# A change to a kernel

A Trainium2 kernel in raw Bass. Each change is traced through the code before it is run; then its result is given, and at the end why.

## The inputs

From the reference program:

~~~python
kernel_name = 'mk_adaln_d1_jaxref_r4_bd4b18'
~~~

The reference program's inputs, by name, type and shape:

~~~text
L0_attn_x: float32 [8, 1024, 256]
L0_attn_A: float32 [256, 256]
L0_attn_B: float32 [256, 256]
L0_attn_C: float32 [256, 256]
L0_attn_gamma: float32 [256]
L0_attn_beta: float32 [256]
L0_ffn_wf: float32 [256, 256]
L0_ffn_uf: float32 [256, 256]
L0_ffn_bf: float32 [256]
L0_ffn_wi: float32 [256, 256]
L0_ffn_ui: float32 [256, 256]
L0_ffn_bi: float32 [256]
L0_ffn_wc: float32 [256, 256]
L0_ffn_uc: float32 [256, 256]
L0_ffn_bc: float32 [256]
L0_ffn_wo: float32 [256, 256]
L0_ffn_uo: float32 [256, 256]
L0_ffn_bo: float32 [256]
L0_ffn_in_c: float32 [256]
L0_c: float32 [8, 256]
L0_wmod: float32 [256, 1536]
~~~

## The kernel

This version passes the check below. Parts that the changes do not touch are left out, as marked.

~~~python
import concourse.bass as bass
from concourse import mybir
from contextlib import ExitStack
class At:
    def __init__(self, i, c):
        self.i, self.c = i, c
    def lin(self, k, c0=0):
        c = k * self.c + c0
        return c if isinstance(self.i, int) else self.i * (2 * k) + c
    def half(self, k, back, c0=0):
        c = k * ((self.c - back) // 2) + c0
        return c if isinstance(self.i, int) else self.i * k + c
def adaln_kernel(nc, x, A, B, C, gamma, beta, wf, uf, bf, wi, ui, bi, wc, uc, bc, wo, uo, bo, in_c, cond, wmod, out):
    f32 = mybir.dt.float32
    f32r = mybir.dt.float32r
    i32 = mybir.dt.int32
    ALU = mybir.AluOpType
    ACT = mybir.ActivationFunctionType
    AX = mybir.AxisListType
    P = 128
    NB, S, D = x.shape
    K = P // NB
    L = S // K
    H = D // P
    SKIP = 16
    PAIRS = L // 2
    SP0 = SKIP // 2
    RP1 = PAIRS - SP0
    W = 2 * D
    EPS = 1e-5
    TOL = 2.0 ** -18
    R1LAG = 5
    UNITS1 = PAIRS + 4
    EARLY = ["B", "A", "C"]
    LATE = ["wf", "wi", "wc", "uf", "ui", "uc", "wo", "uo"]
    FIRST = ["cond", "ca", "x0", "sa", "B", "x1", "x2", "wm1", "A", "x3", "wm2", "x4", "C", "x5"]
    LOADS = {3: ["bias"], 4: ["x6"], 5: ["x7", "wf"], 6: ["wi"], 7: ["wc"], 8: ["uf"], 9: ["ui"], 10: ["uc"],
             11: ["wo"], 12: ["uo"], 26: ["tabs"]}
    PEELED = 18
    RAW = 12
    THREE = 8
    TB = 16
    NT = L // TB
    HT = TB // 2
    POS = TB * K
    ML = 8
    XL = 10
    OL = XL + 9
    NU = NT * NB
    U0 = UNITS1 - RP1 - R1LAG
    LATE1 = {32: (0, 1), 33: (2, 3), 34: (4, 5), 35: (6, 7)}
    CSEQ = [(0, 0, 0, 7), (0, 0, 2, 7), (0, 1, 0, 8), (0, 0, 4, 8), (0, 0, 6, 8), (0, 1, 2, 9), (0, 1, 4, 10), (0, 1, 6, 11)]
    CSEQ += [(T, j, 2 * q, 8 * T + 4 + 4 * j + q) for T in range(1, NT) for j in range(2) for q in range(4)]
    UNITS2 = NU + XL + 1
    NWX = 11
    LAST = NU - NB
    ON_POOL = (LAST, LAST + 2)
    HELD = NU - 4
    ON_DVE = (LAST + 1, LAST + 3, HELD, HELD + 1, HELD + 2)
    STORES = (LAST + 1, LAST + 3, HELD, LAST, HELD + 1, HELD + 2, LAST + 2)
    TANHS = (LAST + 1, LAST + 3, LAST, HELD, LAST + 2, HELD + 1, HELD + 2)
    x_v = x.rearrange("b (k t) d -> (b k) (t d)", k=K)
    x_t = x.rearrange("b (k t) d -> b t k d", k=K)
    out_t = out.rearrange("b (k t) d -> b t k d", k=K)
    wmod_v = wmod.rearrange("(k p) n -> p k n", p=P)
    h_park = nc.dram_tensor("h_park", [L, P, D], f32, kind="Internal").ap()
    h_park_t = h_park.rearrange("t (b k) d -> b t k d", b=NB)
    rows_d = nc.dram_tensor("rows_d", [NB, 4, D], f32, kind="Internal").ap()
    ctx = ExitStack()
    with ctx:
        def sb(name, shape, dt=f32):
            return ctx.enter_context(nc.sbuf_tensor(name, shape, dt))
        def sem(name):
            return ctx.enter_context(nc.semaphore(name))
        ident = sb("ident", [P, P])
        ones = sb("ones", [P, 1])
        mhalf = sb("mhalf", [P, 2])
        epst = sb("epst", [P, 2])
        AT = sb("AT", [P, H, D])
        uoT = sb("uoT", [P, H, D])
        SPLIT = ["C", "wf", "wi", "wc", "uf", "ui", "uc", "wo"]
        whi = {n: sb(n + "T_hi", [P, H, D], f32r) for n in SPLIT}
        wlo = {n: sb(n + "T_lo", [P, H, D], f32r) for n in SPLIT}
        cb1T = sb("cb1T", [P, H, NB])
        sbT = sb("sbT", [P, H, NB])
        sbT_hi = sb("sbT_hi", [P, H, NB], f32r)
        sbT_lo = sb("sbT_lo", [P, H, NB], f32r)
        bias = sb("bias", [P, 3, H])
        biasT = sb("biasT", [P, 3, H, NB])
        c0 = sb("c0", [P, H])
        c0z = sb("c0z", [P, H, NB])
        c0z_hi = sb("c0z_hi", [P, H, NB], f32r)
        c0z_lo = sb("c0z_lo", [P, H, NB], f32r)
        state = sb("state", [P, PAIRS * W])
        hsh = sb("hsh", [P, 2, H, NB, HT, K], f32r)
        hsl = sb("hsl", [P, 2, H, NB, HT, K], f32r)
        hs = sb("hs", [P, H, NB, 4, K])
        hi = sb("hi", [P, 2, H, POS], f32r)
        lo = sb("lo", [P, 2, H, POS], f32r)
        wx = sb("wx", [P, NWX, W])
        xin = sb("xin", [P, 2, W])
        hin = sb("hin", [P, 3, W])
        zn = sb("zn", [P, W])
        xn2 = sb("xn2", [P, W])
        gf = sb("gf", [P, H, POS])
        gg = sb("gg", [P, H, POS])
        cst = sb("cst", [P, H, POS])
        chi = sb("chi", [P, H, POS], f32r)
        clo = sb("clo", [P, H, POS], f32r)
        uvec = sb("uvec", [P, W])
        tA = sb("tA", [P, 2, W])
        tW = sb("tW", [P, 2, D])
        tG = sb("tG", [P, 2, D])
        pre = sb("pre", [P, D])
        h_skip = sb("h_skip", [P, D])
        h_end = sb("h_end", [P, D])
        stA = sb("stA", [P, 2, 2 * NB, 6])
        stB = sb("stB", [P, 2, 6])
        mvA = sb("mvA", [P, 2, 2])
        mvB = sb("mvB", [P, 2, 2])
        veA = sb("veA", [P, 2])
        veB = sb("veB", [P, 2])
        rstdA = sb("rstdA", [P, 2])
        rstdB = sb("rstdB", [P, 2])
        ngA = sb("ngA", [P, 2])
        ngB = sb("ngB", [P, 2])
        nmA = sb("nmA", [P, 2])
        nmB = sb("nmB", [P, 2])
        cnt = sb("cnt", [P, 1])
        miss = sb("miss", [1, 1])
        again = sb("again", [1, 1], i32)
        xpre = (zn[:, :], xn2[:, :], tA[:, 0, :], tA[:, 1, :])
        def htok(p):
            return hin[:, p % 3 if p < THREE else p % 2, :]
        st = stA[:, 0, 0:2, :]
        mv, ve, rstd = mvA, veA, rstdA
        whi["B"], wlo["B"] = chi, clo
        ca1, sa = uvec[:, 0:D], uvec[:, D:W]
        hmT_hi, hmT_lo = (r[:, :, :, :].rearrange("p i m n -> p i (m n)") for r in (hi, lo))
        at = RAW * W
        raw = {n: state[:, at + i * W:at + (i + 1) * W].rearrange("p (m d) -> p m d", m=H) for i, n in enumerate(EARLY)}
        at += len(EARLY) * W
        for i, n in enumerate(LATE):
            raw[n] = wx[:, i, :].rearrange("p (m d) -> p m d", m=H)
        rows = wx[0:NB, len(LATE):len(LATE) + 2, :].rearrange("b i (j d) -> b (i j) d", j=2)
        shr = wx[0:NB, 0:2, :].rearrange("b i (j d) -> b (i j) d", j=2)[:, 0:3, :]
        bo_b = wx[0:NB, len(LATE) + 2, 0:D]
        wm = [state[:, at + 2 * j * W:at + 2 * (j + 1) * W].rearrange("p (k n) -> p k n", k=H) for j in range(3)]
        at += 6 * W
        cn = state[0:NB, at + W:at + W + D]
        csig = state[0:NB, at + W + D:at + 2 * W]
        at += 2 * W
        scT = state[:, at:at + H * NB].rearrange("p (k b) -> p k b", k=H)
        scE = state[:, at + D:at + D + H * P].rearrange("p (k b n) -> p k b n", k=H, b=NB)
        at += W
        mods, signs, sizes = (state[0:NB, at + i * 4 * D:at + (i + 1) * 4 * D].rearrange("b (i d) -> b i d", i=4) for i in range(3))
        at += 12 * D
        gamma_b = state[0:NB, at:at + D]
        beta_b = state[0:NB, at + D:at + 2 * D]
        def bank(name):
            return ctx.enter_context(nc.psum_tensor(name, [P, 512], f32))
        psR, psC, psT, psF, psI, psG, psW, psO = (bank(n) for n in (
            "psR", "psC", "psT", "psF", "psI", "psG", "psW", "psO"))
        BANK = {"B": psI, "A": psG, "C": psI}
        LBANK = (psG, psI)
# ... lines 166 to 290 left out
        def ranges(cuts, end):
            return list(zip(cuts, cuts[1:] + [end]))
        RUNS1 = ranges([*range(PEELED), *range(RP1, UNITS1)], UNITS1)
        def walk(eng, runs, unit):
            for a, b in runs:
                n = (b - a) // 2
                if n < 2:
                    n = 0
                if n:
                    with eng.Fori(0, n) as i:
                        unit(At(i, a), a)
                        unit(At(i, a + 1), a + 1)
                for c in range(a + 2 * n, b):
                    unit(At(0, c), c)
        def pair1(v, ref, back):
            return v.lin(1, SP0 - back) if ref - back < RP1 else v.lin(1, -RP1 - back)
        def has(ref, first, n):
            return first <= ref < first + n
        def tile1(ref):
            return xpre[ref - 2] if 2 <= ref < 6 else xin[:, ref % 2, :]
        def row(p, off=0, n=W):
            return state[:, bass.ds(p * W + off, n)]
        def xb_of(t, m):
            return state[:, (t // 2) * W + m * D + (t % 2) * P:(t // 2) * W + m * D + (t % 2 + 1) * P]
        def pair_of(t, first):
            return t[:, :, :, first:first + 2, :].rearrange("p m b t k -> p m b (t k)")
        def by_chunk(t):
            return t.rearrange("p (b k) -> p b k", b=NB)
        def by_half(t):
            return t.rearrange("p (m b k) -> p m b k", m=H, b=NB)
        def tiles_of(n):
            b = n % NB
            return state[:, (n // NB) * HT * W:(n // NB + 1) * HT * W].rearrange("p (j b d) -> p j b d", j=2, b=NB)[:, :, b, :]
        def two(t):
            return t.rearrange("p (j d) -> p j d", j=2)
        def both(t):
            return t.rearrange("p (o d) -> p o d", o=1).broadcast_to([P, 2, D])
        def projected(T, j, b=None):
            return 1 + max(c for c, (t, i, first, _) in enumerate(CSEQ) if (t, i) == (T, j) and b in (None, first))
        def gb_of(o):
            i = o - LAST
            if i < 0:
                return tG[:, o % 2, :]
            return hin[:, i // 2, i % 2 * D:(i % 2 + 1) * D] if i < 6 else xin[:, 0, (i - 6) * D:(i - 5) * D]
        def sum_of(o):
            return wx[:, o % NWX, :] if o < HELD else (psC, psO, psW, psR)[o - HELD][:, :]
        def tanh_of(o):
            if o < LAST or o in ON_POOL:
                return wx[:, o % NWX, :]
            return {LAST + 1: psI, LAST + 3: psG}[o][:, :] if o < HELD else sum_of(o)
        def split_of(n, few, state_of):
            if n < NU - 2:
                return few[:, n % 2, :, :]
            i = (n - NU + 2) * H * POS
            return state_of[:, 0].rearrange("p m b t k -> p (m b t k)")[:, i:i + H * POS].rearrange("p (k n) -> p k n", k=H)
        def hi_at(n):
            return split_of(n, hi, hsh)
        def lo_at(n):
            return split_of(n, lo, hsl)
        def n_chi(n):
            return n - n // NB + 1
        def apart(eng):
            eng.sem_inc(s_apart, 1)
        def rounds(eng, body, name):
            left = eng.alloc_register("rounds_" + name)
            eng.reg_mov(left, K)
            with eng.Fori(0, left) as r:
                body()
                eng.wait_ge(k_flag, 1)
                eng.reg_mov(left, eng.value_load(again[0:1, 0:1], min_val=0, max_val=K))
                eng.drain().then_inc(r_over, 1)
                eng.wait_ge(r_next, r + 1)
        block = ctx.enter_context(nc.Block())
        @block.sync
        def _(sp):
            weights = dict(zip(("A", "B", "C", "wf", "wi", "wc", "uf", "ui", "uc", "wo", "uo"),
                               (A, B, C, wf, wi, wc, uf, ui, uc, wo, uo)))
            def load(what):
# ... lines 369 to 377 left out
                elif what[0] == "x":
# ... lines 379 to 381 left out
                    done = a_xp[i - 2] if 2 <= i < 6 else a_x[i % 2]
                    sp.dma_start(tile1(i), x_v[:, (SP0 + i) * W:(SP0 + i + 1) * W]).then_inc(done, 16)
                elif what == "bias":
                    for dst, src in ((bias[:, 0, :], bf), (bias[:, 1, :], bi), (bias[:, 2, :], bc), (c0[:, :], in_c)):
# ... lines 386 to 394 left out
            def unit1(v, ref):
                if has(ref, 8, PAIRS - 8):
                    sp.wait_ge(a_tmp, v.lin(2, -2))
                    p = pair1(v, ref, 0)
                    sp.dma_start(xin[:, ref % 2, :], x_v[:, bass.ds(p * W, W)]).then_inc(a_x[ref % 2], 16)
                if has(ref, 2, PAIRS):
                    sp.wait_ge(a_h, v.lin(2, -2))
                    p = pair1(v, ref, 2)
                    sp.dma_start(h_park[bass.ds(p * 2, 2), :, :].rearrange("t p d -> p t d"),
                                 two(htok(ref - 2))).then_inc(a_park3[(ref - 2) % 3] if ref - 2 < THREE else a_park[ref % 2], 16)
                for what in LOADS.get(ref, []):
                    load(what)
            def clear(sems):
                for s in sems:
                    sp.sem_clear(s)
            def steps(n, j):
                first = (n // NB) * TB + j * HT
                return slice(first, first + HT)
            def load_h(c):
                T, j, b, _ = CSEQ[c]
                if c >= 3:
                    sp.wait_ge(s_z, c - 2)
                for i in range(2):
                    sp.dma_start(hin[:, c % 3, i * D:(i + 1) * D],
                                 h_park_t[b + i, T * TB + j * HT:T * TB + (j + 1) * HT, :, :]).then_inc(s_h[c % 3], 16)
            def load_x(m):
                if m >= 2:
                    sp.wait_ge(s_x1, m - 1)
                for j in range(2):
                    sp.dma_start(xin[:, m % 2, j * D:(j + 1) * D],
                                 x_t[m % NB, steps(m, j), :, :]).then_inc(s_x[m % 2], 16)
                sp.dma_start(tA[:, m % 2, :],
                             rows_d[m % NB:m % NB + 1, 0:2, :].rearrange("o i d -> o (i d)").broadcast_to([P, W])
                             ).then_inc(s_tA[m % 2], 16)
            def load_w(n):
                if n == 0:
                    sp.wait_ge(q_wobd, 16)
                if n >= 2:
                    sp.wait_ge(s_wx, n - 1)
                sp.dma_start(tW[:, n % 2, :], rows_d[n % NB:n % NB + 1, 3, :].broadcast_to([P, D])).then_inc(s_tW[n % 2], 16)
            def load_g(o):
                if o >= 2:
                    sp.wait_ge(s_ob, o - 1)
                sp.dma_start(tG[:, o % 2, :], rows_d[o % NB:o % NB + 1, 2, :].broadcast_to([P, D])).then_inc(s_tG[o % 2], 16)
            def load_last():
                sp.wait_ge(s_z, len(CSEQ))
                sp.wait_ge(s_x1, NU)
                for i in range(3):
                    sp.dma_start(two(hin[:, i, :]), rows_d[2 * i:2 * i + 2, 2, :].rearrange("(o b) d -> o b d", o=1)
                                 .broadcast_to([P, 2, D])).then_inc(s_tL, 16)
                sp.dma_start(two(xin[:, 0, :]), rows_d[6:8, 2, :].rearrange("(o b) d -> o b d", o=1)
                             .broadcast_to([P, 2, D])).then_inc(s_tL, 16)
            def store(o):
                if o < LAST:
                    sp.wait_ge(s_fin, o + 1)
                elif o in ON_POOL:
                    sp.wait_ge(s_fp, ON_POOL.index(o) + 1)
                else:
                    sp.wait_ge(s_fin, LAST + ON_DVE.index(o) + 1)
                for j in range(2):
                    sp.dma_start(out_t[o % NB, steps(o, j), :, :],
                                 tiles_of(o)[:, j, :]).then_inc(s_out, 16)
            def unit2(u):
# ... lines 458 to 465 left out
                for c, (_, _, _, at) in enumerate(CSEQ):
                    if c >= 5 and at == u + 2:
                        load_h(c)
                if has(u, ML + 1, NU - 2):
                    load_x(u - ML + 1)
                if u == XL:
                    sp.wait_ge(q_wobr, 1)
# ... lines 473 to 517 left out
        def _(pool):
# ... lines 519 to 549 left out
            def unit1(v, ref):
# ... lines 551 to 561 left out
                if 6 <= ref < 18:
                    tables(ref - 6)
                if ref >= RP1 + R1LAG:
                    low(ref - RP1 - R1LAG)
            def low(p):
                pool.wait_ge(s_hsh, p + 1)
                j, t = p // 4 % 2, p % 4 * 2
                pool.tensor_tensor(pair_of(hsl[:, j], t), pair_of(hs, 2 * p % 4), pair_of(hsh[:, j], t).bitcast(f32),
                                   ALU.subtract).then_inc(s_hsl, 1)
            def xg_of(m):
                pool.wait_ge(s_x[m % 2], 32 * (m // 2 + 1))
                pool.wait_ge(s_tA[m % 2], 16 * (m // 2 + 1))
                xg = two(xin[:, m % 2, :])
                pool.tensor_tensor(xg, xg, both(tA[:, m % 2, D:W]), ALU.add).then_inc(s_xg, 1)
            def unit2(u):
                m, o = u - ML, u - OL
                norm = has(m, 0, NU)
                if u == ML:
                    xg_of(0)
                if norm:
# ... lines 582 to 585 left out
                    pool.tensor_tensor(rstdA[:, :], veA[:, :], mhalf[:, :], ALU.pow).then_inc(s_rA, 1)
                    if u == ML + 1:
                        low(ML)
                    pool.wait_ge(s_rA, m + 1)
                    pool.wait_ge(s_ngA, m + 1)
                    pool.tensor_tensor(nmA[:, :], ngA[:, :], rstdA[:, :], ALU.mult).then_inc(s_nA, 1)
                if has(o, 0, LAST):
# ... lines 593 to 595 left out
                    pool.tensor_tensor(t, t, both(gb_of(o)), ALU.mult).then_inc(s_ob, 1)
                if u == ML + 1:
                    xg_of(1)
                if norm:
                    pool.wait_ge(s_zn, 2 * m + 2)
                    pool.tensor_tensor(two(zn[:, :]), two(zn[:, :]), both(tA[:, m % 2, 0:D]), ALU.mult).then_inc(s_zg, 1)
                if has(u, U0, PAIRS - U0) and u != ML:
                    if o >= 0:
                        pool.wait_ge(s_fin, o + 1)
# ... lines 605 to 641 left out
            def body():
                walk(pool, RUNS1, unit1)
                for u in range(U0, UNITS2):
                    unit2(u)
                last_outputs()
            rounds(pool, body, "pool")
        @block.scalar
        def _(act):
# ... lines 650 to 652 left out
            def weight(name):
                act.wait_ge(q_wT, EARLY.index(name) + 1)
                src = BANK[name][:, :].rearrange("p (k d) -> p k d", k=H)
                dst = whi[name] if name in whi else AT
                act.activation(dst[:, :, :], src, ACT.Copy).then_inc(q_whi, 1)
            def late(i):
                act.wait_ge(q_lT, i + 1)
                dst = whi[LATE[i]] if LATE[i] in whi else uoT
                act.activation(dst[:, :, :], LBANK[i % 2][:, :].rearrange("p (k d) -> p k d", k=H), ACT.Copy).then_inc(q_lhi, 1)
            def prepare():
                act.wait_ge(q_cond, 16)
                act.activation(csig, cn, ACT.Sigmoid).then_inc(q_sig, 1)
            def tanhs(v, tt):
                for m in range(H):
                    act.wait_ge(a_pre, v.lin(4, -4 * R1LAG + 2 * tt + m + 1))
                    act.activation(hs[:, m, :, tt, :], by_chunk(pre[:, m * P:(m + 1) * P]), ACT.Tanh).then_inc(a_tanh, 1)
            def starts():
                for m in range(H):
                    act.activation(hs[:, m, :, 3, 1:K], by_chunk(pre[:, m * P:(m + 1) * P])[:, :, 0:K - 1], ACT.Tanh).then_inc(a_start, 1)
            def unit1(v, ref):
                rec, ahead = has(ref, R1LAG, RP1), ref >= RP1 + R1LAG
                p = ref - RP1 - R1LAG
                if rec:
                    tanhs(v, 0)
# ... lines 677 to 686 left out
                if rec:
                    tanhs(v, 1)
                if ref == RP1 + R1LAG - 1:
                    starts()
                if ahead:
# ... lines 692 to 712 left out
            def step(t):
                if t == 1:
                    act.wait_ge(a_end, 3)
                if t >= 4:
                    act.wait_ge(s_hsl, (t - 4) // 2 + 1)
                if t < 2 * XL:
                    for m in range(H):
                        act.wait_ge(s_pre, 2 * t + m + 1)
                        act.activation(hs[:, m, :, t % 4, :], by_chunk(pre[:, m * P:(m + 1) * P]), ACT.Tanh).then_inc(s_tanh, 1)
                else:
                    act.wait_ge(s_pre, 2 * t + 2)
                    act.activation(hs[:, :, :, t % 4, :], by_half(pre[:, :]), ACT.Tanh).then_inc(s_tanh, H)
            def high(p):
                act.wait_ge(s_tanh, 4 * p + 4)
                if p >= 8:
                    act.wait_ge(s_C, projected(p // 8 - 1, p // 4 % 2))
                j, t = p // 4 % 2, p % 4 * 2
                act.activation(pair_of(hsh[:, j], t), pair_of(hs, 2 * p % 4), ACT.Copy).then_inc(s_hsh, 1)
            def normal(dst, m, nm, rstd, done):
                for j in range(2):
                    act.activation(dst[:, j * D:(j + 1) * D], tiles_of(m)[:, j, :], ACT.Identity, bias=nm[:, j:j + 1],
                                   scale=rstd[:, j:j + 1]).then_inc(done, 1)
            def xn_of(m):
                act.wait_ge(s_nB, m + 1)
                act.wait_ge(s_T, m)
                normal(xn2, m, nmB, rstdB, s_xn)
            def ngA_of(m):
                act.wait_ge(s_mvA, 2 * m + 2)
                act.wait_ge(s_nA, m)
                act.activation(ngA[:, :], mvA[:, :, 0], ACT.Copy, scale=-1.0).then_inc(s_ngA, 1)
            def ng_of(m):
                act.wait_ge(s_mvB, 2 * m + 2)
                act.wait_ge(s_nB, m)
                act.activation(ngB[:, :], mvB[:, :, 0], ACT.Copy, scale=-1.0).then_inc(s_ngB, 1)
            def hi_of(n):
                act.wait_ge(s_T, n + 1)
                if n == 0:
                    act.wait_ge(q_cb, 2)
                if n >= NU - 2:
                    act.wait_ge(s_C, len(CSEQ))
                elif n >= 2:
                    act.wait_ge(s_W, n - 1)
                for k in range(H):
                    act.activation(hi_at(n)[:, k, :], psT[:, k * POS:(k + 1) * POS], ACT.Copy,
                                   scale=cb1T[:, k, n % NB:n % NB + 1]).then_inc(s_hi, 1)
            def unit2(u):
                rec = has(u, U0, PAIRS - U0)
                m, n, o = u - ML, u - XL, u - OL
                if u == ML + 1:
                    ng_of(0)
                if rec:
                    step(2 * u)
                if u == ML + 1:
                    xn_of(0)
                    high(ML)
                    ngA_of(1)
                if has(m - 1, 1, NU - 1):
# ... lines 770 to 773 left out
                if has(o, 0, LAST):
                    act.wait_ge(s_ua, o + 1)
                    act.activation(wx[:, o % NWX, :], wx[:, o % NWX, :], ACT.Tanh).then_inc(s_ot, 1)
                if u == ML + 1:
                    step(2 * u + 1)
                    hi_of(0)
                if has(m, 0, NU):
# ... lines 781 to 784 left out
                    normal(zn, m, nmA, rstdA, s_zn)
                if rec and u != ML + 1:
                    step(2 * u + 1)
                if u == ML:
                    for i, src in enumerate((psW[0:NB, :], psI[0:NB, 0:D])):
                        act.wait_ge(q_gb, 3 + i)
                        act.activation(shr[:, 2 * i:2 * i + 2 - i, :], src.rearrange("b (i d) -> b i d", d=D), ACT.Copy).then_inc(q_shr, 1)
                if has(n + 1, 1, NU - 1):
                    hi_of(n + 1)
                if rec and u != ML:
                    high(u)
                if has(n, NB, LAST) and n % NB == 0:
# ... lines 797 to 829 left out
            def body():
                prepare()
                walk(act, RUNS1, unit1)
                for u in range(U0, UNITS2):
                    unit2(u)
                last_outputs()
            rounds(act, body, "act")
        @block.vector
        def _(dve):
            dve.wait_ge(q_ident, 7)
            def halfw(t, tt):
                return t[:, tt * D:(tt + 1) * D]
# ... lines 842 to 854 left out
            def weight_low(i, name):
                dve.wait_ge(q_whi, EARLY.index(name) + 1)
                dve.tensor_tensor(wlo[name][:, :, :], BANK[name][:, :].rearrange("p (k d) -> p k d", k=H),
                                  whi[name][:, :, :].bitcast(f32), ALU.subtract).then_inc(q_wlo, 1)
            def split_tables():
                dve.wait_ge(q_bias, 16 * 7)
                dve.wait_ge(q_cb, 2)
                dve.tensor_copy(c0z[:, :, 0], c0[:, :]).then_inc(q_sbc, 1)
                dve.tensor_copy(sbT_hi[:, :, :], sbT[:, :, :]).then_inc(q_sbc, 1)
                dve.wait_ge(q_sbc, 1)
                dve.tensor_copy(c0z_hi[:, :, :], c0z[:, :, :]).then_inc(q_sbc, 1)
                dve.wait_ge(q_sbc, 2)
                dve.tensor_tensor(sbT_lo[:, :, :], sbT[:, :, :], sbT_hi[:, :, :].bitcast(f32), ALU.subtract).then_inc(q_sbc, 1)
                dve.wait_ge(q_sbc, 3)
                dve.tensor_tensor(c0z_lo[:, :, :], c0z[:, :, :], c0z_hi[:, :, :].bitcast(f32), ALU.subtract).then_inc(q_sbc, 1)
            def late(i):
                if LATE[i] not in wlo:
                    return
                dve.wait_ge(q_lhi, i + 1)
                dve.tensor_tensor(wlo[LATE[i]][:, :, :], LBANK[i % 2][:, :].rearrange("p (k d) -> p k d", k=H),
                                  whi[LATE[i]][:, :, :].bitcast(f32), ALU.subtract).then_inc(q_llo, 1)
            def adds1(v, tt):
                p = v.lin(1, SP0 - R1LAG)
                for m in range(H):
                    dve.wait_ge(a_r, v.lin(4, -4 * R1LAG + 2 * tt + m + 1))
                    dve.tensor_tensor(pre[:, m * P:(m + 1) * P], (psR, psF)[m][:, 0:P], row(p, m * 2 * P + tt * P, P),
                                      ALU.add).then_inc(a_pre, 1)
            def unit1(v, ref):
                rec, norm, ahead = has(ref, R1LAG, RP1), has(ref, 1, PAIRS), ref >= RP1 + R1LAG
                p = ref - RP1 - R1LAG
                src, dst = tile1(ref - 1), htok(ref - 1)
                def count(tt):
                    if has(ref, 1, PAIRS - 1):
                        if tt == 0:
                            if 2 <= ref < 6:
                                dve.wait_ge(a_xp[ref - 2], 16)
                            else:
                                dve.wait_ge(a_x[ref % 2], v.half(16, 0, 16 if ref < 2 else -16))
                            dve.wait_ge(a_mv, v.lin(2))
                            apart(dve)
                        dve.bn_stats(st[:, tt, :], halfw(tile1(ref), tt)).then_inc(a_stats, 1)
                if rec:
                    dve.wait_ge(a_xb, v.lin(1, 1 - R1LAG))
                    adds1(v, 0)
                if ahead:
                    if p == 0:
                        boundary()
                    dve.wait_ge(a_xb, RP1 + p + 1)
                    step(2 * p)
                if ref - 1 in LATE1:
                    late(LATE1[ref - 1][1])
                if norm:
                    dve.wait_ge(a_stats, v.lin(2))
                    if ref >= 2:
                        dve.wait_ge(a_ve, v.lin(1, -1))
                    apart(dve)
                    for tt in range(2):
                        dve.bn_aggr(mv[:, tt, :], st[:, tt, :]).then_inc(a_mv, 1)
                    pair = ref - 1
                    if 3 <= pair < THREE:
                        dve.wait_ge(a_T, pair - 2)
                    if pair >= THREE:
                        dve.wait_ge(a_T, v.lin(1, -2))
                    if 3 <= pair < THREE + 2:
                        last = max(p for p in range(min(pair, THREE)) if p % 3 == (pair % 3 if pair < THREE else pair % 2))
                        dve.wait_ge(a_park3[last % 3], 16 * (last // 3 + 1))
                    elif pair >= THREE:
                        dve.wait_ge(a_park[(ref - 1) % 2], v.half(16, 1, -8 * THREE))
                    for tt in range(2):
                        dve.wait_ge(a_mv, v.lin(2, tt - 1))
                        dve.scalar_tensor_tensor(halfw(dst, tt), halfw(src, tt), mv[:, tt, 0:1], ca1,
                                                 ALU.subtract, ALU.mult).then_inc(a_tmp, 1)
                if ref == 1:
                    dve.wait_ge(q_mod, 2)
                    dve.tensor_copy(sa, psO[:, 0:D]).then_inc(q_tab, 1)
                if rec:
                    adds1(v, 1)
                if ahead:
                    step(2 * p + 1)
                if ref in LATE1:
                    late(LATE1[ref][0])
                if has(ref, 3, PAIRS):
                    dve.wait_ge(a_hT, v.lin(1, -2))
                    b = (ref - 3) % 2
                    dve.tensor_tensor(hmT_lo[:, b, :], (psT, psC)[b][:, :], hmT_hi[:, b, :].bitcast(f32),
                                      ALU.subtract).then_inc(a_hl, 1)
                count(0)
                count(1)
                if ref == 2:
                    weight_low(0, "B")
                if ref == 5:
                    weight_low(1, "C")
                if ref == 9:
                    dve.wait_ge(q_rowT, 1)
                    dve.tensor_scalar(cb1T[:, :, :], psG[:, 0:H * NB].rearrange("p (m b) -> p m b", m=H), 1.0, None, ALU.add).then_inc(q_cb, 1)
                    dve.tensor_copy(sbT[:, :, :], psG[:, H * NB:2 * H * NB].rearrange("p (m b) -> p m b", m=H)).then_inc(q_cb, 1)
            def boundary():
                dve.wait_ge(a_tanh, 4 * RP1)
                dve.tensor_copy(by_half(h_end[:, :]), hs[:, :, :, 1, :]).then_inc(a_end, 1)
            def step(t):
                xb = state[:, (t // 2) * W:(t // 2 + 1) * W].rearrange("p (m t n) -> p m t n", m=H, t=2)[:, :, t % 2, :]
                if t < 2 * XL:
                    for m in range(H):
                        dve.wait_ge(s_r, 2 * t + m + 1)
                        dve.tensor_tensor(pre[:, m * P:(m + 1) * P], (psR, psF)[m][:, 0:P], xb[:, m, :], ALU.add).then_inc(s_pre, 1)
                else:
                    dve.wait_ge(s_r, 2 * t + 2)
                    dve.tensor_tensor(pre[:, :].rearrange("p (m n) -> p m n", m=H),
                                      psR[:, 0:D].rearrange("p (m n) -> p m n", m=H), xb, ALU.add).then_inc(s_pre, H)
            def projected_tiles(c):
                T, j, b, _ = CSEQ[c]
                dve.wait_ge(s_C, c + 1)
                dve.wait_ge(s_h[c % 3], 32 * (c // 3 + 1))
                z = state[:, T * HT * W + (j * NB + b) * D:T * HT * W + (j * NB + b + 2) * D]
                dve.tensor_tensor(z, (psC, psO)[c % 2][:, :], hin[:, c % 3, :], ALU.add).then_inc(s_z, 1)
                dve.wait_ge(s_z, c + 1)
                apart(dve)
                for i in range(2):
                    dve.bn_stats(stA[:, T % 2, 2 * (b + i) + j, :], halfw(z, i)).then_inc(s_stA, 1)
            def mean_var(m):
                dve.wait_ge(s_stA, 2 * max(projected(m // NB, j, m % NB // 2 * 2) for j in range(2)))
                dve.wait_ge(s_nA, m)
                apart(dve)
                for j in range(2):
                    dve.bn_aggr(mvA[:, j, :], stA[:, m // NB % 2, 2 * (m % NB) + j, :]).then_inc(s_mvA, 1)
            def row_stats(m):
                dve.wait_ge(s_x1, m + 1)
                apart(dve)
                for j in range(2):
                    dve.bn_stats(stB[:, j, :], tiles_of(m)[:, j, :]).then_inc(s_stB, 1)
                dve.wait_ge(s_stB, 2 * m + 2)
                dve.wait_ge(s_nB, m)
                apart(dve)
                for j in range(2):
                    dve.bn_aggr(mvB[:, j, :], stB[:, j, :]).then_inc(s_mvB, 1)
            def scaled_rows(m):
                dve.wait_ge(s_zg, m + 1)
                dve.tensor_tensor(tiles_of(m), two(zn[:, :]), two(xin[:, m % 2, :]), ALU.add).then_inc(s_x1, 1)
            def unit2(u):
                rec = has(u, U0, PAIRS - U0)
                m, n, o = u - ML, u - XL, u - OL
                here = [c for c in range(len(CSEQ)) if CSEQ[c][3] == u]
                if u == ML:
                    projected_tiles(here[0])
                    mean_var(0)
                if rec and u != ML + 1:
                    step(2 * u)
                if u == ML - 1:
                    split_tables()
                if n == NU:
                    last_state()
                elif has(n - 1, 0, NU):
                    dve.wait_ge(s_i, 2 * n)
                    dve.wait_ge(s_g, 2 * n)
                    i2 = psI[:, :].rearrange("p (m n) -> p m n", m=H)
                    dve.tensor_tensor(i2, i2, gg[:, :, :], ALU.mult).then_inc(s_ig, 1)
                    dve.wait_ge(s_fc, n)
                    dve.wait_ge(s_ig, n)
                    if (n - 1) % NB == 0:
                        dve.wait_ge(s_U, (n - 1) // NB)
                    else:
                        dve.wait_ge(s_chi, n_chi(n - 2))
                    dve.tensor_tensor(cst[:, :, :], i2, gf[:, :, :], ALU.add).then_inc(s_c, 1)
                if has(m, 1, NU - 1) and m % NB:
                    mean_var(m)
                if u == ML:
                    projected_tiles(here[1])
                elif here:
                    projected_tiles(here[0])
                if has(m, 1, NU - 1) and m % NB == 0:
                    mean_var(m)
                if has(n - 1, 0, NU) and (n - 1) % NB < NB - 1:
                    dve.wait_ge(s_chi, n_chi(n - 1))
                    dve.tensor_tensor(clo[:, :, :], cst[:, :, :], chi[:, :, :].bitcast(f32), ALU.subtract).then_inc(s_clo, 1)
                if rec:
                    step(2 * u + 1)
                if u == SP0 - 1:
                    dve.wait_ge(s_tanh, 4 * SP0)
                    dve.tensor_copy(by_half(h_skip[:, :]), hs[:, :, :, (SKIP - 1) % 4, :]).then_inc(s_skip, 1)
                    projected_tiles(here[1])
                if u == ML:
                    scaled_rows(0)
                    row_stats(0)
                    step(2 * u + 2)
                    projected_tiles(here[2])
                if u == ML + 1:
                    dve.wait_ge(q_gb, 1)
                    dve.tensor_tensor(rows[:, 3, :], psG[0:NB, 0:D], bo_b, ALU.add).then_inc(q_wobr, 1)
                if has(n + 1, 0, NU):
                    dve.wait_ge(s_hi, 2 * n + 4)
                    for k in range(H):
                        dve.scalar_tensor_tensor(lo_at(n + 1)[:, k, :], psT[:, k * POS:(k + 1) * POS],
                                                 cb1T[:, k, (n + 1) % NB:(n + 1) % NB + 1],
                                                 hi_at(n + 1)[:, k, :].bitcast(f32), ALU.mult, ALU.subtract).then_inc(s_lo, 1)
                if u == XL - 1:
                    dve.wait_ge(q_shc, 1)
                    dve.tensor_tensor(biasT[:, :, :, :], psI[:, D:D + 3 * H * NB].rearrange("p (n m b) -> p n m b", n=3, m=H),
                                      bias[:, :, :].rearrange("p n (m o) -> p n m o", o=1).broadcast_to([P, 3, H, NB]),
                                      ALU.add).then_inc(q_bias0, 1)
                if has(m, 1, NU - 1):
                    scaled_rows(m)
                if has(o, 0, LAST):
                    dve.wait_ge(s_ob, o + 1)
                    dve.tensor_tensor(tiles_of(o), two(wx[:, o % NWX, :]), tiles_of(o), ALU.add).then_inc(s_fin, 1)
                if has(m, 1, NU - 1):
                    row_stats(m)
                if has(n, 0, NU):
                    dve.wait_ge(s_f, 2 * n + 2)
                    prev = cst[:, :, :]
                    if n % NB == 0:
                        prev = c0[:, :].rearrange("p (m o) -> p m o", o=1).broadcast_to([P, H, POS])
                    dve.tensor_tensor(gf[:, :, :], psF[:, :].rearrange("p (m n) -> p m n", m=H), prev, ALU.mult).then_inc(s_fc, 1)
                    if n < HELD:
                        dve.wait_ge(s_W, n + 1)
                        dve.wait_ge(s_tW[n % 2], 16 * (n // 2 + 1))
                        dve.tensor_tensor(two(sum_of(n)), two(psW[:, :]), both(tW[:, n % 2, :]), ALU.add).then_inc(s_wx, 1)
                    elif n < NU - 1:
                        if n == HELD:
                            dve.wait_ge(s_z, len(CSEQ))
                        elif n == HELD + 1:
                            dve.wait_ge(s_u, NT - 1)
                        else:
                            dve.wait_ge(s_wx, HELD)
                        dve.wait_ge(s_tW[n % 2], 16 * (n // 2 + 1))
                        dve.tensor_copy(two(sum_of(n)), both(tW[:, n % 2, :])).then_inc(s_wx, 1)
                if u == PAIRS + 8:
                    dve.wait_ge(s_hsl, PAIRS)
                    dve.tensor_tensor(by_half(pre[:, :]), hs[:, :, :, (L - 1) % 4, :], by_half(h_end[:, :]), ALU.subtract).then_inc(k_diff, 1)
                    dve.wait_ge(k_diff, 1)
                    near = hs[:, 0, 0:4, :, :].rearrange("p b t k -> p (b t k)")
                    dve.tensor_scalar(near, pre[:, :], -TOL, None, ALU.is_ge).then_inc(k_diff, 1)
                    dve.wait_ge(k_diff, 2)
                    dve.scalar_tensor_tensor(pre[:, :], pre[:, :], TOL, near, ALU.is_le, ALU.mult).then_inc(k_diff, 1)
                    dve.wait_ge(k_diff, 3)
                    dve.reduce_sum(cnt[:, :], pre[:, :], AX.X).then_inc(k_diff, 1)
                if u == PAIRS + 9:
                    dve.wait_ge(k_sum, 1)
                    dve.tensor_scalar(miss[:, :], psT[0:1, 0:1], P * D - 0.5, float(K), ALU.is_lt, ALU.mult).then_inc(k_diff, 1)
                    dve.wait_ge(k_diff, 5)
                    dve.tensor_copy(again[:, :], miss[:, :]).then_inc(k_flag, 1)
            def last_state():
                for m in range(H):
                    dve.wait_ge(s_i, 2 * NU - 1 + m)
                    dve.wait_ge(s_g, 2 * NU - 1 + m)
                    i2 = psI[:, m * POS:(m + 1) * POS]
                    dve.tensor_tensor(i2, i2, gg[:, m, :], ALU.mult).then_inc(s_ig, 1)
                    dve.wait_ge(s_fc, NU)
                    dve.wait_ge(s_ig, NU + m)
                    dve.wait_ge(s_chi, n_chi(NU - 2))
                    dve.tensor_tensor(cst[:, m, :], i2, gf[:, m, :], ALU.add).then_inc(s_cl, 1)
            def last_outputs():
                for o in ON_DVE[0:2]:
                    for j, u in enumerate((psF, psT)):
                        dve.wait_ge(s_u, NT + j)
                        half = slice(j * D, (j + 1) * D)
                        last = dve.tensor_tensor(tanh_of(o)[:, half], u[:, 0:D], sum_of(o)[:, half], ALU.add)
                    last.then_inc(s_uz, 1)
                dve.wait_ge(s_tL, 16 * 4)
                for i, o in enumerate(ON_DVE):
                    t = two(tanh_of(o))
                    dve.wait_ge(s_ot, LAST + TANHS.index(o) + 1)
                    dve.tensor_tensor(t, t, both(gb_of(o)), ALU.mult).then_inc(s_oz, 1)
                    dve.wait_ge(s_oz, i + 1)
                    dve.tensor_tensor(tiles_of(o), t, tiles_of(o), ALU.add).then_inc(s_fin, 1)
                t = psR[:, 0:D]
                dve.wait_ge(s_ot, LAST + len(TANHS) + 2)
                dve.tensor_tensor(t, t, gb_of(NU - 1), ALU.mult).then_inc(s_oz, 1)
                dve.wait_ge(s_oz, len(ON_DVE) + 1)
                dve.tensor_tensor(tiles_of(NU - 1)[:, 0, :], t, tiles_of(NU - 1)[:, 0, :], ALU.add).then_inc(s_fin, 1)
            def body():
                prepare()
                dve.tensor_copy(hs[:, :, :, 1, :], by_half(h_skip[:, :])).then_inc(a_end, 1)
                dve.memset(hs[:, :, :, 3, 0:1], 0.0).then_inc(a_end, 1)
                walk(dve, RUNS1, unit1)
                dve.wait_ge(a_xb, PAIRS)
                for u in range(U0, UNITS2):
                    unit2(u)
                last_outputs()
            rounds(dve, body, "dve")
        @block.tensor
        def _(pe):
            pe.wait_ge(q_ident, 7)
            def table(what, ps, first):
                pe.wait_ge(q_wm[what], 16)
                for k in range(H):
                    last = pe.matmul(ps, scE[:, k, :, :].rearrange("p b n -> p (b n)"), wm[0][:, k, first:first + D],
                                     start=(k == 0), stop=(k == H - 1))
                last.then_inc(q_mod, 1)
            def batch_rows(j):
                pe.wait_ge(q_wm[f"wm{j}"], 16)
                pe.wait_ge(q_scT, 2)
                for k in range(H):
                    last = pe.matmul((psF, psR)[j - 1][0:NB, :], scT[:, k, :], wm[j][:, k, :], start=(k == 0), stop=(k == H - 1))
                last.then_inc(q_mod, 1)
            def batch_columns():
                pe.wait_ge(q_col, 2)
                pe.wait_ge(q_whi, 2)
                for i in range(2):
                    for m in range(H):
                        at = (i * H + m) * NB
                        last = pe.transpose(psG[:, at:at + NB], mods[:, 2 - i, m * P:(m + 1) * P], ident[0:NB, 0:NB])
                last.then_inc(q_rowT, 1)
            def transposes(bank, name):
                pe.wait_ge(q_w[name], 16)
                for k in range(H):
                    for m in range(H):
                        ins = pe.transpose(bank[:, k * D + m * P:k * D + (m + 1) * P],
                                           raw[name][:, m, k * P:(k + 1) * P], ident[:, :])
                return ins
            def weight(name):
                if name == "C":
                    pe.wait_ge(q_whi, 1)
                    pe.wait_ge(q_wlo, 1)
                transposes(BANK[name], name).then_inc(q_wT, 1)
            def late(i):
                if i == 0:
                    pe.wait_ge(q_cb, 2)
                elif i == 1:
                    pe.wait_ge(q_whi, len(EARLY))
                    pe.wait_ge(q_wlo, 2)
                else:
                    pe.wait_ge(q_lhi, i - 1)
                    pe.wait_ge(q_llo, i - 1)
                transposes(LBANK[i % 2], LATE[i]).then_inc(q_lT, 1)
            def prepare():
                pe.wait_ge(q_silu, 1)
                for k in range(H):
                    last = pe.transpose(psR[:, k * NB:(k + 1) * NB], csig[:, k * P:(k + 1) * P], ident[0:NB, 0:NB])
                last.then_inc(q_scTp, 1)
                pe.wait_ge(q_scT, 1)
                table("ca", psC[:, D:W], D)
                table("sa", psO[:, 0:D], 0)
                weight("B")
            def recur1(v, tt, first):
                for k in range(H):
                    if not first:
                        pe.wait_ge(a_tanh, v.lin(4, -4 * R1LAG + 2 * tt - 1 + k))
                    for m in range(H):
                        if k == 0 and m == 1 and not first:
                            pe.wait_ge(a_pre, v.lin(4, -4 * R1LAG + 2 * tt))
                        ins = pe.matmul((psR, psF)[m][:, 0:P], AT[:, k, m * P:(m + 1) * P], hs[:, k, :, 1 - tt, :],
                                        start=(k == 0), stop=(k == H - 1), skip_group_check=True)
                        if k == H - 1:
                            ins.then_inc(a_r, 1)
            def unit1(v, ref):
                rec, ahead = has(ref, R1LAG, RP1), ref >= RP1 + R1LAG
                p = ref - RP1 - R1LAG
                if ahead:
                    step(2 * p)
                if ref in LATE1:
                    late(LATE1[ref][0])
                if rec:
                    if ref == R1LAG:
                        pe.wait_ge(q_col, 2)
                        pe.wait_ge(a_end, 2)
                        pe.wait_ge(q_whi, 2)
                    recur1(v, 0, ref == R1LAG)
                def times_b(back, first, end):
                    if not has(ref, back, PAIRS):
# ... lines 1214 to 1258 left out
            def step(t):
                separate = t < 2 * XL
                for k in range(H):
                    if t == 0:
                        pe.wait_ge(a_start, 1 + k)
                    else:
                        pe.wait_ge(s_tanh, 2 * t - 1 + k)
                    for m in range(H):
                        if separate and k == 0 and m == 1 and t > 0:
                            pe.wait_ge(s_pre, 2 * t)
                        ps = (psR, psF)[m][:, 0:P] if separate else psR[:, m * P:(m + 1) * P]
                        ins = pe.matmul(ps, AT[:, k, m * P:(m + 1) * P], hs[:, k, :, (t - 1) % 4, :],
                                        start=(k == 0 and (separate or m == 0)),
                                        stop=(k == H - 1 and (separate or m == H - 1)), skip_group_check=True)
                        if k == H - 1 and separate:
                            ins.then_inc(s_r, 1)
                if not separate:
                    ins.then_inc(s_r, H)
# ... lines 1277 to 1297 left out
            def split3(ps, name, xhi, xlo, start, stop, at=0, columns=POS):
                n = 0
                for m in range(H):
                    for k in range(H):
                        for w, xx in ((whi, xhi), (whi, xlo), (wlo, xhi)):
                            n += 1
                            last = pe.matmul(ps[:, at + m * columns:at + (m + 1) * columns],
                                             w[name][:, k, m * P:(m + 1) * P], xx[:, k, :],
                                             start=(start and n == 1), stop=(stop and n == 6 * H), skip_group_check=True)
                return last
# ... lines 1308 to 1322 left out
            def gate_c(n, i):
                if i == 0:
                    pe.wait_ge(s_chi, n_chi(n - 1))
                    pe.wait_ge(s_clo, n_chi(n - 1))
                split3((psF, psI, psG)[i], ("uf", "ui", "uc")[i], chi[:, :, :], clo[:, :, :], False, True).then_inc(s_gate[i], 1)
            def tokens(m):
                pe.wait_ge(s_xn, 2 * m + 2)
                if m > 0:
                    pe.wait_ge(s_hi, 2 * m)
                    pe.wait_ge(s_lo, 2 * m)
                for k in range(H):
                    for j in range(2):
                        last = pe.transpose(psT[:, k * POS + j * P:k * POS + (j + 1) * P],
                                            xn2[:, j * D + k * P:j * D + (k + 1) * P], ident[:, :])
                last.then_inc(s_T, 1)
# ... lines 1338 to 1354 left out
            def times_uo(g):
                pe.wait_ge(s_c, NB * (g + 1))
                pe.wait_ge(s_z, min(8 * g + 14, 8 * NT))
                for j in range(2):
                    for k in range(H):
                        last = pe.matmul(psO[:, j * D:(j + 1) * D], cst[:, k, j * P:(j + 1) * P], uoT[:, k, :],
                                         start=(k == 0 and j == 0), stop=(k == H - 1), skip_group_check=True)
                last.then_inc(s_U, 1)
            def shift_wo():
                pe.wait_ge(q_lhi, len(LATE))
                pe.wait_ge(q_llo, len(LATE) - 1)
                pe.wait_ge(q_sbc, 5)
                pe.wait_ge(a_xb, PAIRS)
                n = 0
                for k in range(H):
                    for s, w in ((sbT_hi, whi), (sbT_hi, wlo), (sbT_lo, whi)):
                        n += 1
                        last = pe.matmul(psG[0:NB, 0:D], s[:, k, :], w["wo"][:, k, :], start=(n == 1), stop=(n == 3 * H))
                last.then_inc(q_gb, 1)
            def shift_row(i):
                ps = (psW[0:NB, 0:D], psW[0:NB, D:W], psI[0:NB, 0:D])[i]
                n = 0
                for name, shi, slo in ((("wf", "wi", "wc")[i], sbT_hi, sbT_lo), (("uf", "ui", "uc")[i], c0z_hi, c0z_lo)):
                    for k in range(H):
                        for w, few in ((whi, shi), (whi, slo), (wlo, shi)):
                            n += 1
                            last = pe.matmul(ps, few[:, k, :], w[name][:, k, :], start=(n == 1), stop=(n == 12))
                last.then_inc(q_gb, 1)
            def shift_columns():
                pe.wait_ge(q_shr, 2)
                for i in range(3):
                    for m in range(H):
                        at = D + (i * H + m) * NB
                        last = pe.transpose(psI[:, at:at + NB], shr[:, i, m * P:(m + 1) * P], ident[0:NB, 0:NB])
                last.then_inc(q_shc, 1)
            def unit2(u):
                n = u - XL
                x, rec = has(n, 0, NU), has(u, U0, PAIRS - U0)
                here = [c for c in range(len(CSEQ)) if CSEQ[c][3] == u]
                if u == ML:
                    project(here[0])
                if rec:
                    step(2 * u)
                if u == ML:
                    project(here[1])
                    shift_row(1)
                elif here:
                    project(here[0])
                if x:
                    gate_x(n, 0)
                    gate_x(n, 2)
                if rec:
                    step(2 * u + 1)
                if u == ML - 1:
                    project(here[1])
                    shift_wo()
                    shift_row(0)
                if u == ML:
                    shift_row(2)
                    project(here[2])
                if u == XL - 1:
                    tokens(0)
# ... lines 1417 to 1434 left out
            def add_u(o):
                for j in range(2):
                    if o == HELD:
                        pe.wait_ge(s_u, NT + j)
                    last = pe.matmul(sum_of(o)[:, j * D:(j + 1) * D], ident[:, :], uvec[:, j * D:(j + 1) * D],
                                     start=False, stop=True, skip_group_check=True)
                last.then_inc(s_ub, 1)
# ... lines 1442 to 1460 left out
            def body():
                prepare()
                walk(pe, RUNS1, unit1)
                for u in range(U0, UNITS2):
                    unit2(u)
                last_outputs()
            rounds(pe, body, "pe")
_INS = ["L0_attn_x", "L0_attn_A", "L0_attn_B", "L0_attn_C", "L0_attn_gamma", "L0_attn_beta",
        "L0_ffn_wf", "L0_ffn_uf", "L0_ffn_bf", "L0_ffn_wi", "L0_ffn_ui", "L0_ffn_bi", "L0_ffn_wc", "L0_ffn_uc",
        "L0_ffn_bc", "L0_ffn_wo", "L0_ffn_uo", "L0_ffn_bo", "L0_ffn_in_c", "L0_c", "L0_wmod"]
def kernel(**inputs):
# ... lines 1472 to 1477 left out
    for name in _INS:
        a = _np.ascontiguousarray(inputs[name])
        arrays[f"in_{name}_dram"] = a
        args.append(nc.dram_tensor(f"in_{name}_dram", a.shape, _mybir.dt.from_np(a.dtype), kind="ExternalInput").ap())
    shape = inputs["L0_attn_x"].shape
    args.append(nc.dram_tensor("out_0_dram", shape, _mybir.dt.float32, kind="ExternalOutput").ap())
# ... lines 1484 to 1487 left out
~~~

## The check

Each version is built for the chip and then run in the instruction-level simulator with its race detector on. The run must end, and the outputs must be finite and agree with the reference within bounds. A version can fail by a data race, a semaphore race, a deadlock, NaN or inf, wrong values, a read of memory that it has not written, or a refusal by the build. The simulator fills memory that was never written with NaN and refuses most reads of bytes that still belong to an earlier tile.

## Change 1, to the kernel above

~~~diff
--- before.py
+++ after.py
@@ -22,14 +22,14 @@
     K = P // NB
     L = S // K
     H = D // P
-    SKIP = 16
+    SKIP = 18
     PAIRS = L // 2
     SP0 = SKIP // 2
     RP1 = PAIRS - SP0
     W = 2 * D
     EPS = 1e-5
     TOL = 2.0 ** -18
-    R1LAG = 5
+    R1LAG = 6
     UNITS1 = PAIRS + 4
     EARLY = ["B", "A", "C"]
     LATE = ["wf", "wi", "wc", "uf", "ui", "uc", "wo", "uo"]
~~~

### Trace

1. The diff has one hunk.
   - `SKIP` goes 16 -> 18. It feeds `SP0`, `RP1`, the x pair order, the `h_skip` slot and the branch `if u == SP0 - 1`.
   - `R1LAG` goes 5 -> 6. It feeds the first-pass lag in units, the semaphore offsets for `a_r`, `a_pre`, `a_tanh` and `a_xb`, and `U0`.
   - No buffer shape changes.

2. Derived numbers. `SP0` goes 8 -> 9 and `RP1` goes PAIRS-8 -> PAIRS-9. The sum `RP1 + R1LAG` was PAIRS-3 and remains PAIRS-3. `U0 = UNITS1 - RP1 - R1LAG` is PAIRS+4-(PAIRS-3) = 7 both times. The second pass therefore still starts in the same units: `ahead` covers p = 0..6, and `unit2` starts at u = 7.

3. First-pass counts. At ref 6, `adds1(v, 0)` waits `a_r` for -24+0+m+1+4*6 = 1 and 2, and `recur1` with `first` raises exactly those. `dve.wait_ge(a_xb, v.lin(1, 1 - R1LAG))` asks for 1. The last `rec` unit is RP1+5, which gives 4*RP1 tanh increments, matching `boundary`'s `a_tanh, 4 * RP1`. These counts stay consistent.

4. Loop split. Does the peeled list still cover the runs? Taking PAIRS = 32 (`LATE1` reaches 35 and UNITS1 would be 36), RP1 is 23. The rolled run is 17..23 exclusive, six units, so i = 0..2 covers 17..22 with no remainder. Every rolled ref stays below RP1, so `pair1` picks one branch throughout. This closes.

5. Staging memory. The x order now starts at pair 9, so state row 12, where `raw["B"]` lies, belongs to tile 3 instead of tile 4. Rows 13 and up are likewise reached one tile earlier. Could a projection write overwrite raw weights or `mods` before they are read? The writes to `row(p)` and their waits fall in the left-out parts of `unit1`, so this stays open and carries no verdict.

6. Slots at the skip. The second pass writes step t to `hs` slot t % 4. Step 17 uses slot 1, and `(SKIP - 1) % 4` is 17 % 4 = 1. The wait `s_tanh, 4 * SP0` asks for 36, which is two steps times two increments over nine pairs. Step 17 belongs to u = 8, and step(2*u+1) precedes the copy. The copy itself is right.

7. The same branch also holds `projected_tiles(here[1])`. From `CSEQ`, the entries at unit 7 are c = 0 and 1, at unit 8 c = 2, 3, 4, and at unit 9 c = 5. Before the change `SP0 - 1` was 7, so u = 7 handled c = 0 through `elif here: projected_tiles(here[0])` and c = 1 in this branch.

8. Vector at u = 7 after the change: `if u == ML` is false, since ML is 8. `elif here` runs `projected_tiles(0)`, which leaves `s_z` at 1. `if u == SP0 - 1` is now 7 == 8, false, so c = 1 is skipped. No other printed branch at u = 7 calls `projected_tiles`.

9. The tensor side still has `if u == ML - 1: project(here[1])`, tied to ML and not SP0, so PE projects c = 1 at unit 7. The two engines now disagree about the sequence.

10. Vector at u = 8: `if u == ML: projected_tiles(here[0])` is c = 2. It waits `s_C >= 3` and `s_h[2] >= 32`, then adds with `.then_inc(s_z, 1)`, taking `s_z` from 1 to 2. Next comes `dve.wait_ge(s_z, c + 1)`, which asks for 3. Could another engine supply the missing count? Printed code elsewhere only waits on `s_z` (`load_h`, `load_last`, `times_uo`), and it counts projected tiles added by Vector. Vector's own next increments are behind this wait, so it never passes. If PE's `project(2)` instead holds for the drain of an earlier bank (its body is left out), Vector stops earlier, at `s_C`; the result is the same.

11. Consequences. Pool and Act then wait on counts Vector no longer raises, and PE on Act's `s_tanh`: `step(16)` in Vector comes after the stuck call at u = 8, so `s_pre` does not reach 34 and Act's tanh for step 16 stalls. Even past the wait, the branch at u = 8 would run c = 3 a second time. The `rounds` loop never reaches `k_flag`.

12. Ranking. The stopped wait in step 10 is reached on every schedule. The earlier staging overlap of step 5 is only possible and its guards are unprinted; it would surface as a data race if they were too weak. The forecast is a hang with Vector waiting for `s_z >= 3` at unit 8.

Verdict before the run: it deadlocks (chance of passing: 2 in 100).

### Result

The version deadlocked.

~~~text
DeadlockException: Deadlock detected!
simulate(): machine quiescent with 43 timeline(s) still parked — deadlock:
  core 0 I-1147: parked on SemWait { wait: SyncWait { sync_type: semaphore, id: 192, ant_name: Some("s_mvA"), wait_mode: sem_ge_imm, wait_value: Some(2), wait_reg: None }, receive_overhead_ns: 35 }
  core 0 I-259: parked on SemWait { wait: SyncWait { sync_type: semaphore, id: 190, ant_name: Some("s_z"), wait_mode: sem_ge_imm, wait_value: Some(3), wait_reg: None }, receive_overhead_ns: 0 }
  core 0 I-2717: parked on SemWait { wait: SyncWait { sync_type: semaphore, id: 184, ant_name: Some("s_pre"), wait_mode: sem_ge_imm, wait_value: Some(33), wait_reg: None }, receive_overhead_ns: 8 }
  core 0 I-4900: parked on SemWait { wait: SyncWait { sync_type: semaphore, id: 190, ant_name: Some("s_z"), wait_mode: sem_ge_imm, wait_value: Some(3), wait_reg: None }, receive_overhead_ns: 11 }
  core 0 I-7654: parked on SemWait { wait: SyncWait { sync_type: semaphore, id: 185, ant_name: Some("s_tanh"), wait_mode: sem_ge_imm, wait_value: Some(33), wait_reg: None }, receive_overhead_ns: 29 }
[cut]
~~~

## Trying a fix

Steps 7 to 10 found it: the parked `s_z` waits for 3 match Vector's missing c = 1 addition, and `s_pre` 33 is step 16, m = 0. The new `SKIP` moves the branch to unit 8; only the `h_skip` copy belongs there, the projection to `ML - 1`.

~~~diff
--- before.py
+++ after.py
@@ -1032,4 +1032,5 @@
                     dve.wait_ge(s_tanh, 4 * SP0)
                     dve.tensor_copy(by_half(h_skip[:, :]), hs[:, :, :, (SKIP - 1) % 4, :]).then_inc(s_skip, 1)
+                if u == ML - 1:
                     projected_tiles(here[1])
                 if u == ML:
~~~

Vector again adds c = 0 and 1 at unit 7, so `s_z` reaches 3 after c = 2, and unit 8 does not repeat c = 3. The copy waits for `s_tanh` 36 before `scaled_rows(0)`; Act's printed part of step 17 needs nothing that follows it. Slot 1 is rewritten only by step 21, behind later `s_pre` counts. Left-out waits on `s_skip` and the staging rows moved one tile earlier remain the risks. Chance of passing: 75 in 100.

The patched version passed the check.

The pass confirms that the split restores c = 1 at unit 7 and that the copy fits at unit 8. It cures the fault, adds no wait and keeps both new values. The guards on staging rows and `s_skip` in left-out lines were not read, and the patched version was not run on a chip. "Slot 1 is rewritten only by step 21" is false: step 21 is the next writer, and steps 25, 29 and so on follow.

## Why change 1 failed

The rule is that a wait must not ask for a count that only later instructions of the same engine can supply. Here `dve.wait_ge(s_z, c + 1)` numbers the projections in `CSEQ` order, and Vector alone raises `s_z`, so a skipped entry stops it for good. Before the change `SP0 - 1` equalled `ML - 1`, which protected the call. The same wait would hang a chip, by the code's arithmetic; not run there.

The trace in hindsight. The forecast was right, and by the right cause. Steps 7 to 10 decided it, and they hold. The result settles step 10's doubt about the left-out `project` body only in part: the parked waits fit a Vector stopped at `s_z`, but the message names no engines. Step 5's staging question rested on left-out lines of `unit1`. The patched version keeps `SKIP` 18 and `R1LAG` 6 and passes, so the checker found no race there; that proves nothing about a chip.

To carry over. When a constant that selects a unit is changed, list every statement inside its `if` and check that each one depends on that constant, rather than on another one (`ML` here) that merely had a matching value. Then recount the semaphore that an in-order sequence such as `s_z` relies on.
